# A change to a kernel

A Trainium2 kernel in raw Bass. Each change is traced through the code before it is run; then its result is given, and at the end why.

## The inputs

From the reference program:

~~~python
kernel_name = 'mk_gnn_preln_d4_gnn_r32_c52d49'
~~~

The reference program's inputs, by name, type and shape:

~~~text
x: float32 [3125, 64]
src: int32 [53125]
dst: int32 [53125]
edge_attr_64: float32 [53125, 64]
edge_attr_8: float32 [53125, 8]
edge_type_64: int32 [53125]
edge_weight: float32 [53125]
L0_gnn_relation_emb: float32 [64, 64]
L0_gnn_W: float32 [128, 64]
L1_gnn_Wk1: float32 [64, 64]
L1_gnn_Wk2: float32 [64, 64]
L1_gnn_Wk3: float32 [64, 576]
L1_gnn_Wv1: float32 [64, 64]
L1_gnn_Wv2: float32 [64, 64]
L1_gnn_Wv3: float32 [64, 576]
L1_gnn_W_logit: float32 [128, 4]
L1_gnn_W_out: float32 [576, 64]
L2_gnn_W1: float32 [64, 64]
L2_gnn_b1: float32 [64]
L2_gnn_gamma: float32 [64]
L2_gnn_beta: float32 [64]
L2_gnn_W2: float32 [64, 64]
L2_gnn_b2: float32 [64]
L3_gnn_W_self: float32 [64, 64]
L3_gnn_b_self: float32 [64]
L3_gnn_W_neigh: float32 [64, 64]
L3_gnn_b_neigh: float32 [64]
L3_gnn_W_var: float32 [64, 64]
L3_gnn_b_var: float32 [64]
~~~

## The kernel

This version passes the check below. Parts that the changes do not touch are left out, as marked.

~~~python
import concourse.bass as bass
from concourse import mybir
from contextlib import ExitStack
F32 = mybir.dt.float32
I32 = mybir.dt.int32
BF16 = mybir.dt.bfloat16
ALU = mybir.AluOpType
ACT = mybir.ActivationFunctionType
AX = mybir.AxisListType
ds = bass.ds
PE, DVE, ACTIVATION, SP = (mybir.EngineType.PE, mybir.EngineType.DVE, mybir.EngineType.Activation,
                           mybir.EngineType.SP)
N, E, D = 3125, 53125, 64
P = 128
BLOCKS = -(-N // P)
NP = BLOCKS * P
TILES = -(-E // P)
STEPS = TILES + BLOCKS - 1
U = 4
GROUPS = STEPS // U
RING = 2
ITERS = GROUPS // RING
DEEP = 5
# ... lines 24 to 26 left out
Q = 110
W = 4 * P
EPAD = E + P + 123
# ... lines 30 to 32 left out
BANK = 512
EPS = 1e-5
CLEAR = 3 * 488
HELD = 11
CHUNKS = [(f, min(BANK, NP - f)) for f in range(0, NP, BANK)]
# ... lines 38 to 42 left out
        self.sb, self.pb, self.sem, self.a, self.out, self.ctx = sb, pb, sem, a, out, ctx
# ... lines 44 to 47 left out
    def __init__(self, eng, sem, base=0):
        self.eng, self.sem, self.base, self.n = eng, sem, base, 0
# ... lines 50 to 53 left out
    def link(self, ins):
        self.inc(ins)
        self.eng.wait_ge(self.sem, self.base + self.n)
# ... lines 57 to 60 left out
def some(nc, engine, row, at, n, max_val):
    return nc.values_load_multi_w_load_instructions(
        row[0:1, ds(at, n)], engines=[engine], min_val=0, max_val=max_val,
        skip_runtime_bounds_check_because="the tables are sums of 0 / 1 over the blocks, clamped to the edges")[1]
def blocks_at(nc, engine, blk, g, groups=1):
    return some(nc, engine, blk[:, 0, :], g * U, U * groups, BLOCKS - 1)
def split3(nc, c, name, x):
    parts = c.sb(name + "parts", [P, BLOCKS, 3, D], BF16, c.layer)
    s_v = c.sem(name + "v")
    with nc.sbuf_tensor(name + "rest", [P, BLOCKS, D], F32) as rest, nc.Block(name) as block:
        @block.vector
        def _(dve):
            V = nc.vector
            v = Chain(dve, s_v)
            v.link(V.tensor_copy(parts[:, :, 0, :], x[:]))
            v.link(V.tensor_tensor(rest[:], x[:], parts[:, :, 0, :], ALU.subtract))
            v.link(V.tensor_copy(parts[:, :, 1, :], rest[:]))
            v.link(V.tensor_tensor(parts[:, :, 2, :], rest[:], parts[:, :, 1, :], ALU.subtract))
# ... lines 79 to 81 left out
        last = T.matmul(out, onehot, parts[:, ds(blk, 1), j, :].rearrange("p a d -> p (a d)"), start=(j == 0),
                        stop=(j == 2))
    return last
def columns_at(nc, engine, blk, g, groups=1):
    return some(nc, engine, blk[:, 1, :], g * U, U * groups, 4 * BANK - AGG)
def program(nc, a, out):
    with ExitStack() as ctx:
        def sb(name, shape, dt=F32, stack=ctx):
            return stack.enter_context(nc.sbuf_tensor(name, shape, dt))
        def pb(name, shape, stack):
            return stack.enter_context(nc.psum_tensor(name, shape, F32))
        used = []
        def sem(name):
            used.append(nc.alloc_semaphore(name))
            return used[-1]
# ... lines 97 to 105 left out
        c.ident = sb("ident", [P, P])
        c.ones = sb("ones", [P, P])
        c.zeros = sb("zeros", [P, BANK])
# ... lines 109 to 113 left out
        c.edge0 = sb("edge0", [1, STEPS + 3 * U], I32)
# ... lines 115 to 117 left out
        rows = nc.dram_tensor("rows", (NP, D), F32, kind="Internal").ap()
        c.rows_flat, c.rows = rows, rows.rearrange("(b p) d -> p b d", p=P)
        c.blkD = sb("blkD", [1, 2, STEPS + RING * U], I32)
        c.blkS = sb("blkS", [1, 2, STEPS + RING * U], I32)
        c.prevD2 = sb("prevD2", [1, STEPS], I32)
# ... lines 123 to 130 stand in the diff
        c.val_dram = nc.dram_tensor("val_dram", (P, STEPS * 9), F32, kind="Internal").ap()
        c.recS_dram = nc.dram_tensor("recS_dram", (P * STEPS, 4), I32, kind="Internal").ap()
        c.adj = nc.dram_tensor("adj", (P * ITERS * CLEAR, 1), F32, kind="Internal").ap()
        c.entry, c.entryI = c.recS[:, 0:STEPS, 3].bitcast(F32), c.recS[:, 0:STEPS, 0]
        c.table = nc.dram_tensor("table", (NP, 2 * D), F32, kind="Internal").ap()
# ... lines 136 to 152 left out
def blocks_of(ps, width):
    for j in range(4):
        n = min(7, BLOCKS - 7 * j)
        yield (slice(7 * j, 7 * j + n),
               ps[:, j * BANK:j * BANK + n * AGG].rearrange("p (b f) -> p b f", f=AGG)[:, :, 0:width])
def segment_exp(nc, c, name, L, pen, heads, rows=None):
    st = ExitStack()
    sb, pb, sem = c.sb, c.pb, c.sem
    with st:
        X = sb(name + "X", [Q, heads, W], F32, st)
        F = sb(name + "F", [Q, W], F32, st)
# ... lines 164 to 178 left out
        block = st.enter_context(nc.Block(name))
        if rows is not None:
            @block.sync
            def _(sp):
                sp.dma_start(X[:], rows).then_inc(s_in, 16)
# ... lines 184 to 220 left out
        def _(act):
            for n in range(heads):
                act.wait_ge(s_m, n + 1)
                nc.scalar.activation(X[:, n, :], X[:, n, :], ACT.Exp).then_inc(s_ex, 1)
        @block.tensor
        def _(pe):
# ... lines 227 to 231 left out
            for n in range(heads):
# ... lines 233 to 236 left out
                pe.wait_ge(s_e, n + 1)
                T.transpose(ps_e[:, 0, :], F[:, W - 1:W], c.ident[0:Q, 0:Q])
                T.transpose(ps_e[:, 1, :], B[:, 0:1], c.ident[0:Q, 0:Q]).then_inc(s_er, 1)
                pe.wait_ge(s_cr, n + 1)
                T.transpose(ps_c[:, 0:1], carry[:, 0, 0:Q], c.ident[0:1, 0:1])
                T.transpose(ps_c[:, 1:2], carry[:, 1, 2:Q + 2], c.ident[0:1, 0:1]).then_inc(s_cc, 1)
                pe.wait_ge(s_ex, n + 1)
                for j in range(4):
                    last = T.transpose(ps_b[:, j, :], X[:, n, j * P:(j + 1) * P], c.ident[0:Q, 0:Q])
                last.then_inc(s_b, 1)
def weighted_sums(nc, c, name, order, G, EX, ps):
    st = ExitStack()
    sb, sem = c.sb, c.sem
    loc, blk = (c.locD, c.blkD) if order == "dst" else (c.locS, c.blkS)
# ... lines 251 to 258 stand in the diff
            V = nc.vector
            with dve.Fori(0, GROUPS // DEEP) as i:
                for h in range(DEEP):
                    g = i * DEEP + h
                    dve.wait_ge(s_used, g + 1)
                    V.tensor_tensor(H[h][:], bc(c.iota[:, None, :], [P, U, P]),
                                    bc(loc[:, ds(g * U, U)].unsqueeze(2), [P, U, P]), ALU.is_equal).then_inc(s_h, 1)
                    V.tensor_tensor(Y[h][:, :, 0:D], G[:, ds(g * U, U), :], bc(EX[:, ds(g * U, U), :], [P, U, D]),
                                    ALU.mult).then_inc(s_y, 1)
        @block.scalar
        def _(act):
            with act.Fori(0, GROUPS // DEEP) as i:
                for h in range(DEEP):
# ... lines 272 to 292 stand in the diff
    sb, pb, sem, a = c.sb, c.pb, c.sem, c.a
    st = ExitStack()
    full = [P, BLOCKS, D]
    with st:
        G = sb("l0G", [P, STEPS, D], F32, st)
        L = sb("l0L", [P, STEPS, 1], F32, st)
# ... lines 299 to 343 left out
            def _(act):
                act.wait_ge(s_q, 1)
                nc.scalar.activation(t.s[:], t.s[:], ACT.Sqrt).then_inc(s_r, 1)
            @block.tensor
            def _(pe):
                pe.wait_ge(s_w, 32)
                nc.tensor.matmul(ps_rw[:, 0:D], WT[:, 0:D], relT[:], start=True, stop=True)
                nc.tensor.matmul(ps_rw[:, D:2 * D], WT[:, D:2 * D], relT[:], start=True, stop=True).then_inc(s_rw, 1)
        for hop in range(2):
# ... lines 353 to 359 stand in the diff
                    @block.vector
# ... lines 361 to 368 stand in the diff
                        v.link(V.reciprocal(t.s[:], t.s[:]))
                        v.link(V.tensor_tensor(agg[:, :, 0:D], agg[:, :, 0:D], bc(t.s[:].unsqueeze(2), full), ALU.mult))
                        v.link(V.tensor_tensor(emb[:], emb[:], agg[:, :, 0:D], ALU.add))
# ... lines 372 to 382 left out
                    def _(act):
                        act.wait_ge(s_q, 1)
                        nc.scalar.activation(t.s[:], t.s[:], ACT.Sqrt).then_inc(s_r, 1)
def layer0_tables(nc, c, name, emb, T1, parts, RW):
    sb, pb, sem = c.sb, c.pb, c.sem
    with ExitStack() as st:
        rows = sb(name + "rows", [P, BLOCKS, 2 * D], F32, st)
# ... lines 390 to 392 left out
        s_t = sem(name + "t"); s_c = sem(name + "c"); s_m = sem(name + "m"); s_v = sem(name + "v"); s_o = sem(name + "o")
        groups = [(b, min(4, BLOCKS - b)) for b in range(0, BLOCKS, 4)]
        block = st.enter_context(nc.Block(name))
# ... lines 396 to 411 left out
        def _(act):
            for j, (b, n) in enumerate(groups):
                act.wait_ge(s_t, j + 1)
                if j >= 2:
                    act.wait_ge(s_m, j - 1)
                nc.scalar.copy(eT[j % 2][:, 0:n * P], ps_t[j % 2][:, 0:n * P]).then_inc(s_c, 1)
# ... lines 418 to 432 left out
        def _(sp):
            sp.wait_ge(s_v, 1 + 2 * len(groups))
            sp.dma_start(c.table.rearrange("(b p) f -> p b f", p=P), rows[:]).then_inc(s_o, 16)
            sp.wait_ge(s_o, 16)
def layer0_logits(nc, c, name, G, L, T1, typ, W1, W2, K3, hop):
    sb, pb, sem, a = c.sb, c.pb, c.sem, c.a
    base = hop * ITERS
    with ExitStack() as st:
        R = [sb(f"{name}R{h}", [P, U, 2 * D], F32, st) for h in range(RING)]
# ... lines 442 to 449 left out
        ea, gv = ea_gv[0:D, :], ea_gv[D:P, :]
        u = sb(name + "u", [P, 4, W], F32, st)
        kk = sb(name + "kk", [P, W], F32, st)
# ... lines 453 to 457 left out
        s_g = [sem(f"{name}g{h}") for h in range(RING)]; s_loc = [sem(f"{name}loc{h}") for h in range(RING)]
        s_ht = sem(name + "ht"); s_s = sem(name + "s"); s_used = sem(name + "used"); s_keep = sem(name + "keep")
        s_v = sem(name + "v"); s_clear = sem(name + "clear")
# ... lines 461 to 466 stand in the diff
            for g in range(GROUPS):
                h = g % RING
                if g >= RING:
                    pool.wait_ge(s_used, g - 1)
                    pool.wait_ge(s_keep, g - 1)
                for k in range(U):
                    nc.gpsimd.indirect_dma_start(
                        out=R[h][:, k, :], out_offset=None, in_=c.table,
                        in_offset=bass.IndirectOffsetOnAxis(ap=c.recS[:, g * U + k, 1:2], axis=0)).then_inc(s_g[h], 16)
        @block.sync
        def _(sp):
# ... lines 478 to 531 stand in the diff
                A.activation(gk[:], ps_g[:], ACT.Gelu_apprx_tanh).then_inc(s_a2, 1)
# ... lines 533 to 553 stand in the diff
            def turned_onehot(h, loads):
                dve.wait_ge(s_loc[h], loads * 16)
                V.tensor_scalar(HT[h][:], loc[h][:], c.iota_p[:, 0:1], None, ALU.is_equal).then_inc(s_ht, 1)
            def outer(i):
                dve.wait_ge(s_a2, i + 1)
                dve.wait_ge(s_sh, (i + 1) * 32)
                for n in range(4):
                    V.tensor_tensor(u[:, n, :], u[:, n, :], gk[:], ALU.mult).then_inc(s_u, 1)
            def scores(i, h):
# ... lines 563 to 568 left out
                dve.wait_ge(s_g[h], (i + 1) * (16 * U))
                V.tensor_tensor(S[:], ps_s[h], R[h][:, :, D:], ALU.add).then_inc(s_used, 1)
                dve.wait_ge(s_used, g + 1)
                v.link(V.tensor_tensor(S[:], S[:], one[:], ALU.mult))
                v.link(V.tensor_reduce(e[:], S[:], AX.X, ALU.add))
                v.link(V.scalar_tensor_tensor(L[:, ds(g * U, U), 0], e[:], 0.2, e[:], ALU.mult, ALU.max))
# ... lines 575 to 583 stand in the diff
            def first_layer(n):
                pe.wait_ge(s_ea, (n + 1) * (16 * U))
                T.matmul(ps_m[:], W1[:], ea, start=True, stop=True).then_inc(s_m1, 1)
# ... lines 587 to 590 left out
            def key_rows(i, read):
                if read:
                    pe.wait_ge(s_kc, i)
# ... lines 594 to 599 left out
                last.then_inc(s_kd, 1)
            def source_scores(g, h, blk, read):
                pe.wait_ge(s_ht, g + RING + 1)
                if read:
                    pe.wait_ge(s_used, g - 1)
                for k in range(U):
                    last = rows_of_slots(T, ps_s[h][:, k, :], HT[h][:, k * P:(k + 1) * P], T1, blk[k])
                last.then_inc(s_s, 1)
            def iteration(i):
# ... lines 609 to 617 stand in the diff
            first_layer(1)
            iteration(0)
            with pe.Fori(1, ITERS) as i:
                iteration(i)
def node_linear(nc, c, name, terms, dest, bias, add):
    sb, pb, sem = c.sb, c.pb, c.sem
    n_t = len(terms)
    with ExitStack() as st:
# ... lines 626 to 628 left out
        s_t = sem(name + "t"); s_c = sem(name + "c"); s_m = sem(name + "m"); s_v = sem(name + "v")
        groups = [(b, min(4, BLOCKS - b)) for b in range(0, BLOCKS, 4)]
        block = st.enter_context(nc.Block(name))
        @block.tensor
        def _(pe):
            q = 0
            for j, (b, n) in enumerate(groups):
                for X, _ in terms:
                    if q >= 2:
                        pe.wait_ge(s_c, q - 1)
# ... lines 639 to 651 left out
        def _(act):
            q = 0
            for j, (b, n) in enumerate(groups):
                if j >= 2:
                    act.wait_ge(s_m, j - 1)
                for i in range(n_t):
                    act.wait_ge(s_t, q + 1)
                    nc.scalar.copy(eT[j % 2][:, i, 0:n * P], ps_t[q % 2][:, 0:n * P]).then_inc(s_c, 1)
                    q += 1
# ... lines 661 to 675 left out
    sem = c.sem
# ... lines 677 to 690 left out
        def _(act):
            act.wait_ge(s_q, 1)
            nc.scalar.activation(t.s[:], t.s[:], ACT.Sqrt).then_inc(s_r, 1)
        @block.sync
        def _(sp):
            sp.wait_ge(s_h, 1)
            sp.dma_start(c.rows, h[:]).then_inc(s_o, 16)
            sp.wait_ge(s_o, 16)
def layer2(nc, c):
    sb, sem, a = c.sb, c.sem, c.a
    full = [P, BLOCKS, D]
    st = ExitStack()
    with st:
        A = [sb(f"l2A{j}", [P, NP], F32, st) for j in range(HELD)]
# ... lines 705 to 717 left out
            def _(sp):
                for j in range(HELD):
                    sp.dma_start(A[j][:], rows_of[j]).then_inc(s_A[j], 16)
# ... lines 721 to 754 left out
            def _(act):
                act.wait_ge(s_q, 1)
                nc.scalar.activation(t.s[:], t.s[:], ACT.Sqrt).then_inc(s_r, 1)
# ... lines 758 to 783 left out
            def _(act):
                act.wait_ge(s_q, 1)
                nc.scalar.activation(mean[:], mean[:], ACT.Sqrt).then_inc(s_r, 1)
            @block.tensor
            def _(pe):
                for j in range(2):
                    pe.wait_ge(s_s, j + 1)
                    nc.tensor.matmul(ps[:, j, :], c.ones[:], sums[:], start=True, stop=True).then_inc(s_m, 1)
        matrix_product(nc, c, "l2c1", 1, A, s_A, rows_of, h, Wt[1], dinv, c.x, None)
def matrix_product(nc, c, name, conv, A, s_A, rows_of, h, Wt, dinv, dest, bias):
    sb, pb, sem = c.sb, c.pb, c.sem
# ... lines 795 to 801 left out
        ps = pb(name + "ps", [P, len(CHUNKS) * BANK], st)
        ps_o = [pb(name + "ps_o", [P, BANK], st)[:, 0:4 * D], ps[:, 0:4 * D]]
        ps_o = [o.rearrange("p (u d) -> p u d", u=4) for o in ps_o]
        s_used = sem(name + "used"); s_sum = sem(name + "sum"); s_ct = sem(name + "ct"); s_o = sem(name + "o")
        s_x = sem(name + "x")
        block = st.enter_context(nc.Block(name))
        @block.sync
        def _(sp):
            for n in range(HELD, BLOCKS):
                b, j, _ = use[n]
                sp.wait_ge(s_used, n - HELD + 1)
                sp.dma_start(A[j][:], rows_of[b]).then_inc(s_A[j], 16)
# ... lines 814 to 847 left out
        def _(act):
            for q, (f, w) in enumerate(CHUNKS):
                act.wait_ge(s_sum, q + 1)
                nc.scalar.copy(oT[:, f:f + w], ps[:, f:f + w]).then_inc(s_ct, 1)
        @block.vector
        def _(dve):
            V = nc.vector
            for q, (b, n) in enumerate(groups):
                dve.wait_ge(s_o, q + 1)
                for k in range(n):
                    V.scalar_tensor_tensor(dest[:, b + k, :], ps_o[q % 2][:, k, :], dinv[:, b + k:b + k + 1],
                                           dest[:, b + k, :] if bias is None else bias, ALU.mult, ALU.add
                                           ).then_inc(s_x, 1)
# ... lines 861 to 869 left out
def layer3(nc, c):
    sb, sem, a = c.sb, c.sem, c.a
    full = [P, BLOCKS, D]
    st = ExitStack()
    with st:
        src = sb("l3src", [P, STEPS + U], I32, st)
        h = sb("l3h", full, F32, st)
        G = sb("l3G", [P, STEPS, D], F32, st)
        L = sb("l3L", [P, STEPS, 1], F32, st)
# ... lines 879 to 883 left out
        agg = sb("l3agg", [P, BLOCKS, D + 1], F32, st)
        s_in = sem("l3_in"); s_v = sem("l3_v")
        with nc.Block("l3_start") as block:
            @block.sync
            def _(sp):
                sp.dma_start(src[:], c.src_dram).then_inc(s_in, 16)
                for i, k in enumerate(("self", "neigh", "var")):
                    sp.dma_start(Wt[i][:], a[f"l3_WT_{k}"]).then_inc(s_in, 16)
                    sp.dma_start(row[:, i, :], a[f"l3_b_{k}"].partition_broadcast(P)).then_inc(s_in, 16)
                sp.wait_ge(s_in, 16 * 7)
            @block.vector
            def _(dve):
                v = Chain(dve, s_v)
                dve.wait_ge(s_in, 16 * 7)
                for i in (1, 2):
                    v.link(nc.vector.tensor_tensor(row[:, 0, :], row[:, 0, :], row[:, i, :], ALU.add))
        norm_and_table(nc, c, "l3n", h, t)
        with ExitStack() as c.layer, nc.psum_tensor("l3ps1", [P, 28, 2 * D], F32) as ps:
# ... lines 902 to 904 left out
            with nc.Block("l3_sums") as block:
                @block.vector
                def _(dve):
                    v = Chain(dve, s_v)
                    v.link(nc.vector.tensor_copy(mean[:, 0:16, :], ps[:, 0:16, 0:D]))
                    v.link(nc.vector.tensor_copy(square[:, 0:16, :], ps[:, 0:16, D:2 * D]))
                @block.scalar
                def _(act):
# ... lines 913 to 919 stand in the diff
                @block.vector
                def _(dve):
# ... lines 922 to 925 left out
                    v.link(V.tensor_tensor(mean[:], mean[:], bc(t.s[:].unsqueeze(2), full), ALU.mult))
# ... lines 927 to 934 stand in the diff
                    v.link(V.reciprocal(t.s[:], t.s[:]))
                    v.link(V.tensor_tensor(agg[:, :, 0:D], agg[:, :, 0:D], bc(t.s[:].unsqueeze(2), full), ALU.mult))
        node_linear(nc, c, "l3w", [(h, Wt[0]), (agg, Wt[1]), (t.w, Wt[2])], c.x, row[:, 0, :], True)
def layer3_logits(nc, c, src, x, G, L, ps):
    sb, pb, sem = c.sb, c.pb, c.sem
    name = "l3a"
    with ExitStack() as st:
        Z = [sb(f"{name}Z{h}", [P, U, 2 * D], F32, st) for h in range(RING)]
        H = [sb(f"{name}H{h}", [P, U, P], F32, st) for h in range(RING)]
# ... lines 944 to 948 left out
        s_g = [sem(f"{name}g{h}") for h in range(RING)]
        s_loc = [sem(f"{name}loc{h}") for h in range(RING)]
        s_h = sem(name + "h"); s_ht = sem(name + "ht"); s_q = sem(name + "q")
        s_used = sem(name + "used"); s_v = sem(name + "v"); s_sum = sem(name + "sum")
        s_sq = sem(name + "sq")
        block = st.enter_context(nc.Block(name))
        @block.gpsimd
        def _(pool):
            for g in range(GROUPS):
                h = g % RING
                if g >= RING:
                    pool.wait_ge(s_g[h], (g // RING) * (16 * U))
                for k in range(g * U, (g + 1) * U):
                    nc.gpsimd.indirect_dma_start(
                        out=G[:, k, :], out_offset=None, in_=c.rows_flat,
                        in_offset=bass.IndirectOffsetOnAxis(ap=src[:, k:k + 1], axis=0)).then_inc(s_g[h], 16)
        @block.sync
        def _(sp):
            def node_rows(g, h):
                sp.wait_ge(s_ht, g + 1)
                sp.dma_start(loc[h][:], c.loc_dram[ds(g * W, W)].partition_broadcast(P)).then_inc(s_loc[h], 16)
            node_rows(0, 0)
            with sp.Fori(0, ITERS) as i:
                for h in range(RING):
                    node_rows(i * RING + (h + 1), (h + 1) % RING)
            sp.wait_ge(s_loc[0], 16 * (ITERS + 1))
        @block.scalar
        def _(act):
            A = nc.scalar
            with act.Fori(0, ITERS) as i:
                for h in range(RING):
# ... lines 980 to 982 left out
                    rows = G[:, ds(g * U, U), :]
# ... lines 984 to 1040 left out
HEADS = 4
HEAD_D = [(max(0, (F1 // HEADS * n - D) // 8), (F1 // HEADS * (n + 1) - D) // 8) for n in range(HEADS)]
OUTER = 8 * D
M1 = F1 + HEADS + 1
MPAD = M1 + 1
def layer1(nc, c):
    sb, sem, a = c.sb, c.sem, c.a
    full = [P, BLOCKS, D]
    G = nc.dram_tensor("l1_G", (P, STEPS * D), F32, kind="Internal").ap()
    hidden = c.hidden
    st = ExitStack()
    with st:
        src = sb("l1src", [P, STEPS + U], I32, st)
        val = sb("l1val", [P, STEPS, 9], F32, st)
        L = sb("l1L", [P, STEPS, HEADS], F32, st)
# ... lines 1056 to 1061 left out
            def _(sp):
                sp.dma_start(src[:], c.src_dram).then_inc(s_in, 16)
                sp.dma_start(val[:].rearrange("p s f -> p (s f)"), c.val_dram).then_inc(s_in, 16)
                sp.dma_start(Wl[:], a["l1_W_logit"]).then_inc(s_in, 16)
                for b in range(2):
                    sp.dma_start(V3[b * D:(b + 1) * D, 0:OUTER], a["l1_Wv3"][:, D:F1]).then_inc(s_in, 16)
                    sp.dma_start(V3[b * D:(b + 1) * D, OUTER:F1], a["l1_Wv3"][:, 0:D]).then_inc(s_in, 16)
                sp.wait_ge(s_in, 16 * 7)
# ... lines 1070 to 1078 left out
        with nc.sbuf_tensor("l1pos", [P, STEPS, HEADS], F32) as pos, nc.Block("l1_weights") as block:
# ... lines 1080 to 1090 left out
            def _(act):
                act.wait_ge(s_q, 1)
                nc.scalar.activation(L[:], L[:], ACT.Sqrt).then_inc(s_r, 1)
# ... lines 1094 to 1096 left out
def layer1_logits(nc, c, src, x, L, G, Wl):
    sb, pb, sem, a = c.sb, c.pb, c.sem, c.a
    name = "l1a"
    with ExitStack() as st:
        R = [sb(f"{name}R{h}", [P, U, D], F32, st) for h in range(RING)]
        loc = [sb(f"{name}loc{h}", [P, W], F32, st) for h in range(RING)]
        HT = [sb(f"{name}HT{h}", [P, W], BF16, st) for h in range(RING)]
        kk = [sb(f"{name}kk{h}", [P, W], F32, st) for h in range(RING)]
# ... lines 1105 to 1108 left out
        ps_l = [pb(f"{name}ps_l{h}", [P, BANK], st)[:, 0:U * HEADS].rearrange("p (u n) -> p u n", u=U) for h in range(RING)]
        s_g = [sem(f"{name}g{h}") for h in range(RING)]; s_G = [sem(f"{name}G{h}") for h in range(RING)]
        s_loc = [sem(f"{name}loc{h}") for h in range(RING)]; s_kk = [sem(f"{name}kk{h}") for h in range(RING)]
        s_ht = sem(name + "ht"); s_q = sem(name + "q"); s_z = sem(name + "z"); s_t = sem(name + "t")
        s_sc = sem(name + "sc"); s_l = sem(name + "l"); s_L = sem(name + "L")
        block = st.enter_context(nc.Block(name))
        @block.gpsimd
        def _(pool):
            for g in range(GROUPS):
                h = g % RING
                if g >= RING:
                    pool.wait_ge(s_z, g - 1)
                    pool.wait_ge(s_G[h], (g // RING) * 16)
                for k in range(U):
                    nc.gpsimd.indirect_dma_start(
                        out=R[h][:, k, :], out_offset=None, in_=c.rows_flat,
                        in_offset=bass.IndirectOffsetOnAxis(ap=src[:, g * U + k:g * U + k + 1], axis=0)).then_inc(s_g[h], 16)
        @block.sync
        def _(sp):
            def node_rows(g, h):
                sp.wait_ge(s_ht, g + 1)
                sp.dma_start(loc[h][:], c.loc_dram[ds(g * W, W)].partition_broadcast(P)).then_inc(s_loc[h], 16)
# ... lines 1131 to 1165 stand in the diff
            def turned_onehot(h, loads):
                dve.wait_ge(s_loc[h], loads * 16)
                V.tensor_scalar(HT[h][:], loc[h][:], c.iota_p[:, 0:1], None, ALU.is_equal).then_inc(s_ht, 1)
            def product(g, i, h, read):
                dve.wait_ge(s_q, g + 1)
                dve.wait_ge(s_g[h], (i + 1) * (16 * U))
                if read:
                    dve.wait_ge(s_t, g - 1)
                V.tensor_tensor(z[h][:], bc(ps_q[h][:, :, None, :], [P, U, 2, D]), bc(R[h][:, :, None, :], [P, U, 2, D]),
                                ALU.mult).then_inc(s_z, 1)
            def scal(g, i, h):
                dve.wait_ge(s_t, g + 1)
                dve.wait_ge(s_kk[h], (i + 1) * 16)
                dve.wait_ge(s_l, g + 1)
                V.tensor_tensor(scT[h][:], ps_z[h][:], kk[h][:], ALU.mult).then_inc(s_sc, 1)
# ... lines 1181 to 1200 left out
        def _(pe):
# ... lines 1202 to 1226 left out
            with pe.Fori(1, ITERS) as i:
                g = i * RING
                both = blocks_at(nc, PE, c.blkD, g, RING)
# ... lines 1230 to 1239 left out
    sb, pb, sem, a = c.sb, c.pb, c.sem, c.a
# ... lines 1241 to 1243 left out
        R = [sb(f"{name}R{h}", [P, U, D], F32, st) for h in range(RING)]
        H = [sb(f"{name}H{h}", [P, U, P], F32, st) for h in range(RING)]
# ... lines 1246 to 1248 left out
        Y = [sb(f"{name}Y{h}", [P, U, MPAD], F32, st) for h in range(RING)]
# ... lines 1250 to 1252 left out
        s_h = sem(name + "h"); s_k = sem(name + "k"); s_v = sem(name + "v"); s_we = sem(name + "we")
        s_d = sem(name + "d"); s_seg = sem(name + "seg"); s_acc = sem(name + "acc"); s_x = sem(name + "x")
        s_z = sem(name + "z"); s_xs = sem(name + "xs"); s_xq = sem(name + "xq")
# ... lines 1256 to 1258 left out
        block = st.enter_context(nc.Block(name))
# ... lines 1260 to 1406 left out
    sb, pb, sem, a = c.sb, c.pb, c.sem, c.a
# ... lines 1408 to 1420 left out
        block = st.enter_context(nc.Block(name))
        @block.sync
        def _(sp):
            sp.dma_start(Wo[:, 0:4, :], a["l1_W_out"][D:F1, :].rearrange("(c p) o -> p c o", p=P)).then_inc(s_in, 16)
            sp.dma_start(Wo[0:D, 4, :], a["l1_W_out"][0:D, :]).then_inc(s_in, 16)
# ... lines 1426 to 1444 left out
        def _(act):
            act.wait_ge(s_q, 1)
            nc.scalar.activation(z[:], z[:], ACT.Sqrt).then_inc(s_r, 1)
            for b in range(BLOCKS):
                act.wait_ge(s_t, b + 1)
                if b >= 2:
                    act.wait_ge(s_o, b - 1)
                nc.scalar.copy(aT[b % 2][:, 0:4, :], ps_t[b % 2][:]).then_inc(s_c, 1)
                nc.scalar.copy(aT[b % 2][0:D, 4, :], ps_u[b % 2]).then_inc(s_c, 1)
# ... lines 1454 to 1478 left out
        def _(sp):
            sp.dma_start(c.out.rearrange("(b p) d -> p b d", p=P), c.x[:]).then_inc(s_out, 16)
            sp.wait_ge(s_out, 16)
def prepare(nc, c):
    st, banks = ExitStack(), ExitStack()
    sb, pb, sem, a = c.sb, c.pb, c.sem, c.a
    NB = BLOCKS
    with st:
        recD = sb("recD", [P, STEPS + U, 4], I32, st)
        frecD = sb("frecD", [P, STEPS, 9], F32, st)
# ... lines 1489 to 1504 left out
        blk = sb("blk", [P, 2, STEPS], F32, st)
        off = sb("off", [P, STEPS], F32, st)
        seven = sb("seven", [P, 2, STEPS], F32, st)
        before = sb("before", [P, P], F32, st)
        after = sb("after", [P, P], F32, st)
# ... lines 1510 to 1537 left out
        s_cs = sem("p_cnt_copied"); s_base = sem("p_base")
        s_oh = sem("p_onehots"); s_new = sem("p_new_counts"); s_C = sem("p_counts_set")
# ... lines 1540 to 1547 stand in the diff
        def _(sp):
            sp.dma_start(srcI[:], a["edges_by_partition"]).then_inc(s_in, 16)
# ... lines 1550 to 1554 left out
            rows = a["src_by_tile"]
            def values(g):
                e0 = some(nc, SP, c.edge0, g * U, U, E)
                for k in range(U):
                    sp.dma_start(frecD[:, ds(g * U + k, 1), :].rearrange("p a f -> p (a f)"),
                                 a["edge_values"][ds(e0[k], P), :]).then_inc(s_frec, 16)
# ... lines 1561 to 1607 left out
            for h in range(RING):
                pool.wait_ge(s_sc[h], TITERS * U * 16)
# ... lines 1610 to 1621 stand in the diff
                for k in range(U):
# ... lines 1623 to 1635 stand in the diff
            V = nc.vector
            v.link(V.memset(c.recS[:], 0))
# ... lines 1638 to 1690 left out
            with dve.Fori(0, TITERS) as i:
                for h in range(RING):
                    at = i * (RING * U) + h * U
# ... lines 1694 to 1816 left out
                    last.then_inc(s_selr, 1)
                    new_counts(g + 1, (h + 1) % RING)
# ... lines 1819 to 1824 stand in the diff
    with st:
# ... lines 1826 to 1829 left out
        ps_key = [pb(f"ps_key{o}", [Q, BANK], st) for o in range(2)]
# ... lines 1831 to 1835 left out
        s_out = sem("k_out"); s_srcc = sem("k_srcs"); s_rs = sem("k_records"); s_v = sem("k_v"); s_key = sem("k_key"); s_t = sem("k_turned")
        s_c = sem("k_copied"); s_prev = sem("k_prev"); s_pen = sem("k_pen"); s_nxt = sem("k_next")
        block = st.enter_context(nc.Block("slots"))
        @block.sync
        def _(sp):
            sp.dma_start(c.recS[:, 0:STEPS, :].rearrange("p s f -> p (s f)"),
                         c.recS_dram.rearrange("(p s) f -> p (s f)", p=P)).then_inc(s_rs, 16)
            sp.dma_start(c.val_dram, frecD[:].rearrange("p s f -> p (s f)")).then_inc(s_out, 16)
# ... lines 1844 to 1852 left out
        def _(act):
            for o in range(2):
                act.wait_ge(s_lt, o + 1)
                nc.scalar.copy(LT[o][:], ps_loc[o][:]).then_inc(s_ltc, 1)
# ... lines 1857 to 1881 left out
        def _(pe):
# ... lines 1883 to 1888 left out
            for o, pen in ((0, c.penD), (1, c.penS)):
                pe.wait_ge(s_key, o + 1)
                for j in range(4):
                    last = T.transpose(ps_key[o][:, j * P:(j + 1) * P], key[:, o, j:STEPS:4], c.ident[:])
                last.then_inc(s_t, 1)
            for o, pen in ((0, c.penD), (1, c.penS)):
                pe.wait_ge(s_c, o + 1)
# ... lines 1896 to 1901 stand in the diff
    with ExitStack() as st:
# ... lines 1903 to 1913 left out
        last = sb(name + "last", [P, STEPS], F32, st)
# ... lines 1915 to 1921 left out
        ps_l = pb(name + "ps_l", [P, 4, Q], st)
# ... lines 1923 to 1926 left out
        s_l = sem(name + "l"); s_f = sem(name + "f"); s_lq = sem(name + "lq"); s_spare = sem(name + "spare")
        block = st.enter_context(nc.Block("matrix_entries"))
        @block.gpsimd
        def _(pool):
            nc.gpsimd.iota(spare[:], pattern=[[P, STEPS]], base=NP * NP, channel_multiplier=1,
                           allow_small_or_imprecise_dtypes=True).then_inc(s_spare, 1)
# ... lines 1933 to 2000 left out
def kernel(**inputs):
# ... lines 2002 to 2010 left out
    arrays = {
        "edges_by_partition": np.pad(by_p, ((0, 0), (0, TPAD - TILES), (0, 0))),
        "dst_by_partition": np.pad(dst, (0, full), constant_values=NP - 1).reshape(P, TILES),
        "src_by_tile": np.pad(by_p[:, :, 0].T, ((0, TPAD - TILES), (0, 0))).reshape(-1),
        "edges": np.stack([np.pad(v, (0, EPAD - E), constant_values=w)
                           for v, w in ((src, 0), (dst, NONE), (typ, 0), (src, 0))], 1),
        "edge_values": np.pad(np.concatenate([f["edge_weight"][:, None], f["edge_attr_8"]], 1),
# ... lines 2018 to 2024 stand in the diff
        **{"l3_WT_" + k: f["L3_gnn_W_" + k].T for k in ("self", "neigh", "var")},
        **{"l3_b_" + k: f["L3_gnn_b_" + k] for k in ("self", "neigh", "var")},
        "x": np.pad(f["x"], ((0, NP - N), (0, 0))),
    }
    nc = bacc.Bacc("TRN2", target_bir_lowering=False, num_devices=1)
    arrays = {k: np.ascontiguousarray(v) for k, v in arrays.items()}
# ... lines 2031 to 2036 left out
~~~

## The check

Each version is built for the chip and then run in the instruction-level simulator with its race detector on. The run must end, and the outputs must be finite and agree with the reference within bounds. A version can fail by a data race, a semaphore race, a deadlock, NaN or inf, wrong values, a read of memory that it has not written, or a refusal by the build. The simulator fills memory that was never written with NaN and refuses most reads of bytes that still belong to an earlier tile.

## Change 1, to the kernel above

~~~diff
--- before.py
+++ after.py
@@ -123,8 +123,7 @@
         c.x = sb("x", [P, BLOCKS, D])
         c.src_dram = nc.dram_tensor("src_dram", (P, STEPS + U), I32, kind="Internal").ap()
         c.locS_dram = nc.dram_tensor("locS_dram", ((STEPS + U) * P,), F32, kind="Internal").ap()
-        c.sh2_all = nc.dram_tensor("sh2_all", (8, EPAD), F32, kind="Internal").ap()
-        c.sh2 = nc.dram_tensor("sh2", (8, (STEPS + U) * P), F32, kind="Internal").ap()
+        c.sh2 = nc.dram_tensor("sh2", (8, (STEPS + 2 * U) * P), F32, kind="Internal").ap()
         c.keys = nc.dram_tensor("keys", (P, STEPS * P), F32, kind="Internal").ap()
         c.hidden = nc.dram_tensor("hidden", (D, (STEPS + U) * P), F32, kind="Internal").ap()
         c.loc_dram = nc.dram_tensor("loc_dram", ((STEPS + U) * P,), F32, kind="Internal").ap()
@@ -251,8 +250,8 @@
     F = D + 1
     with st:
         H = [sb(f"{name}H{h}", [P, U, P], F32, st) for h in range(DEEP)]
-        Y = [sb(f"{name}Y{h}", [P, U, F], F32, st) for h in range(DEEP)]
-        s_h = sem(name + "h"); s_y = sem(name + "y"); s_e = sem(name + "e"); s_used = sem(name + "used")
+        Y = [sb(f"{name}Y{h}", [P, U, P], F32, st) for h in range(DEEP)]
+        s_h = sem(name + "h"); s_y = sem(name + "y"); s_e = sem(name + "e"); s_used = sem(name + "used"); s_z = sem(name + "z")
         block = st.enter_context(nc.Block(name))
         @block.vector
         def _(dve):
@@ -272,21 +271,26 @@
                     g = i * DEEP + h
                     act.wait_ge(s_used, g + 1)
                     nc.scalar.copy(Y[h][:, :, D:F], EX[:, ds(g * U, U), :]).then_inc(s_e, 1)
+        @block.gpsimd
+        def _(pool):
+            for h in range(DEEP):
+                nc.gpsimd.memset(Y[h][:, :, F:P], 0.0).then_inc(s_z, 1)
         @block.tensor
         def _(pe):
             T = nc.tensor
             pe.sem_inc(s_used, DEEP)
-            for j in range(16):
-                T.matmul(ps[:, (j % 4) * BANK:(j % 4 + 1) * BANK], c.zeros[:, 0:P], c.zeros[:], start=True, stop=True)
+            for j in range(14):
+                T.matmul(ps[:, 4 * (j % 7):4 * (j % 7 + 1), :], c.zeros[:, 0:P], c.zeros[:], start=True, stop=True)
+            pe.wait_ge(s_z, DEEP)
             with pe.Fori(0, GROUPS // DEEP) as i:
                 for h in range(DEEP):
                     g = i * DEEP + h
-                    cols = columns_at(nc, PE, blk, g)
+                    at = blocks_at(nc, PE, blk, g)
                     pe.wait_ge(s_h, g + 1)
                     pe.wait_ge(s_y, g + 1)
                     pe.wait_ge(s_e, g + 1)
                     for k in range(U):
-                        last = T.matmul(ps[:, ds(cols[k], F)], H[h][:, k, :], Y[h][:, k, :], start=False, stop=True,
+                        last = T.matmul(ps[:, ds(at[k], 1), :].rearrange("p a f -> p (a f)"), H[h][:, k, :], Y[h][:, k, :], start=False, stop=True,
                                         skip_group_check=True)
                     last.then_inc(s_used, 1)
 def layer0(nc, c):
@@ -353,7 +357,7 @@
             layer0_tables(nc, c, f"l0t{hop}", emb, t.w, T1, RW)
             layer0_logits(nc, c, f"l0a{hop}", G, L, T1, typ, K.s, K.w, K3, hop)
             segment_exp(nc, c, f"l0e{hop}", L, c.penS, 1)
-            with nc.psum_tensor(f"l0ps{hop}", [P, 4 * BANK], F32) as ps:
+            with nc.psum_tensor(f"l0ps{hop}", [P, 28, P], F32) as ps:
                 weighted_sums(nc, c, f"l0s{hop}", "src", G, L, ps)
                 s_v = sem(f"l0u{hop}"); s_q = sem(f"l0q{hop}"); s_r = sem(f"l0r{hop}")
                 with nc.sbuf_tensor(f"l0agg{hop}", [P, BLOCKS, D + 1], F32) as agg, nc.Block(f"l0_update{hop}") as block:
@@ -361,8 +365,7 @@
                     def _(dve):
                         V = nc.vector
                         v = Chain(dve, s_v)
-                        for b, view in blocks_of(ps, D + 1):
-                            v.link(V.tensor_copy(agg[:, b, :], view))
+                        v.link(V.tensor_copy(agg[:], ps[:, 0:BLOCKS, 0:D + 1]))
                         den = agg[:, :, D:D + 1]
                         v.link(V.tensor_scalar(t.s[:].unsqueeze(2), den, 0.0, None, ALU.is_equal))
                         v.link(V.tensor_tensor(t.s[:].unsqueeze(2), den, t.s[:].unsqueeze(2), ALU.add))
@@ -461,6 +464,7 @@
         s_ea = sem(name + "ea"); s_sh = sem(name + "sh"); s_m1 = sem(name + "m1"); s_a1 = sem(name + "a1")
         s_m2 = sem(name + "m2"); s_a2 = sem(name + "a2"); s_av = sem(name + "av"); s_u = sem(name + "u")
         s_kd = sem(name + "kd"); s_kc = sem(name + "kc"); s_ks = sem(name + "ks"); s_hs = sem(name + "hs")
+        clear = c.adj.rearrange("(p f) a -> p (f a)", p=P)
         block = st.enter_context(nc.Block(name))
         @block.gpsimd
         def _(pool):
@@ -478,54 +482,33 @@
             def source_rows(g, h):
                 sp.wait_ge(s_ht, g + 1)
                 sp.dma_start(loc[h][:], c.locS_dram[ds(g * W, W)].partition_broadcast(P)).then_inc(s_loc[h], 16)
-            def edges(n):
-                e0 = some(nc, SP, c.edge0, (base + n) * U, U, E)
-                for k in range(U):
-                    sp.dma_start(ea[:, k * P:(k + 1) * P], a["l1_edges"][:, ds(e0[k], P)]).then_inc(s_ea, 16)
-            def harmonics(n):
-                rows = c.sh2[:, ds((base + n) * W, W)]
-                for b in range(2):
-                    sp.dma_start(u[b * D:(b + 1) * D, :, :], rows[b:8:2, :].partition_broadcast(D)).then_inc(s_sh, 16)
-            def iteration(i):
+            source_rows(0, 0)
+            with sp.Fori(0, ITERS) as i:
                 source_rows(i * RING + 1, 1)
-                sp.wait_ge(s_kd, i + 1)
-                harmonics(i + 1)
-                sp.wait_ge(s_kc, i + 1)
-                sp.dma_start(c.keys[:, ds((base + i) * W, W)], kk[:]).then_inc(s_ks, 16)
-                sp.wait_ge(s_av, i + 2)
-                sp.dma_start(c.hidden[:, ds((base + i + 1) * W, W)], gv).then_inc(s_hs, 16)
+                source_rows(i * RING + 2, 0)
                 if hop == 0:
                     sp.dma_start(clear[:, ds(i * CLEAR, CLEAR)].rearrange("p (a f) -> p a f", a=3),
                                  bc(c.zeros[:, None, 0:CLEAR // 3], [P, 3, CLEAR // 3])).then_inc(s_clear, 16)
-                sp.wait_ge(s_m1, i + 3)
-                edges(i + 3)
-                source_rows(i * RING + 2, 0)
-            clear = c.adj.rearrange("(p f) a -> p (f a)", p=P)
-            source_rows(0, 0)
-            edges(0)
-            harmonics(0)
-            for n in range(1, 3):
-                sp.wait_ge(s_m1, n)
-                edges(n)
-            sp.wait_ge(s_av, 1)
-            sp.dma_start(c.hidden[:, base * W:(base + 1) * W], gv).then_inc(s_hs, 16)
-            with sp.Fori(0, ITERS) as i:
-                iteration(i)
-            sp.wait_ge(s_ks, 16 * ITERS)
-            sp.wait_ge(s_hs, 16 * (ITERS + 1))
-            sp.wait_ge(s_sh, 32 * (ITERS + 1))
-            sp.wait_ge(s_ea, 16 * U * (ITERS + 3))
             sp.wait_ge(s_loc[0], 16 * (ITERS + 1))
             if hop == 0:
                 sp.wait_ge(s_clear, 16 * ITERS)
         @block.scalar
         def _(act):
             A = nc.scalar
+            def edges(n):
+                e0 = some(nc, ACTIVATION, c.edge0, (base + n) * U, U, E)
+                for k in range(U):
+                    act.dma_start(ea[:, k * P:(k + 1) * P], a["l1_edges"][:, ds(e0[k], P)]).then_inc(s_ea, 16)
+            def harmonics(n):
+                rows = c.sh2[:, ds((base + n) * W, W)]
+                for b in range(2):
+                    act.dma_start(u[b * D:(b + 1) * D, :, :], rows[b:8:2, :].partition_broadcast(D)).then_inc(s_sh, 16)
             def keep(i, h):
                 act.wait_ge(s_g[h], (i + 1) * (16 * U))
                 A.copy(G[:, ds((i * RING + h) * U, U), :], R[h][:, :, 0:D]).then_inc(s_keep, 1)
             def first_gelu(n):
                 act.wait_ge(s_m1, n + 1)
+                edges(n + 1)
                 A.activation(g1[:], ps_m[:], ACT.Gelu_apprx_tanh).then_inc(s_a1, 1)
             def second_gelu(n, again):
                 act.wait_ge(s_m2, n + 1)
@@ -533,21 +516,35 @@
                 if again:
                     act.wait_ge(s_hs, n * 16)
                 A.activation(gv, ps_v, ACT.Gelu_apprx_tanh).then_inc(s_av, 1)
+            def keep_hidden(n):
+                act.wait_ge(s_av, n + 1)
+                act.dma_start(c.hidden[:, ds((base + n) * W, W)], gv).then_inc(s_hs, 16)
             def iteration(i):
                 keep(i, 0)
                 act.wait_ge(s_kd, i + 1)
+                harmonics(i + 1)
                 if not isinstance(i, int):
                     act.wait_ge(s_ks, i * 16)
                 A.copy(kk[:], ps_k[:]).then_inc(s_kc, 1)
                 second_gelu(i + 1, True)
+                act.wait_ge(s_kc, i + 1)
+                act.dma_start(c.keys[:, ds((base + i) * W, W)], kk[:]).then_inc(s_ks, 16)
                 first_gelu(i + 2)
+                keep_hidden(i + 1)
                 keep(i, 1)
+            edges(0)
+            harmonics(0)
             first_gelu(0)
             second_gelu(0, False)
             first_gelu(1)
+            keep_hidden(0)
             iteration(0)
             with act.Fori(1, ITERS) as i:
                 iteration(i)
+            act.wait_ge(s_ks, 16 * ITERS)
+            act.wait_ge(s_hs, 16 * (ITERS + 1))
+            act.wait_ge(s_sh, 32 * (ITERS + 1))
+            act.wait_ge(s_ea, 16 * U * (ITERS + 3))
         @block.vector
         def _(dve):
             V = nc.vector
@@ -575,9 +572,9 @@
             dve.sem_inc(s_ht, RING)
             turned_onehot(0, 1)
             with dve.Fori(0, ITERS) as i:
+                scores(i, 0)
                 outer(i)
-                for h in range(RING):
-                    scores(i, h)
+                scores(i, 1)
         @block.tensor
         def _(pe):
             T = nc.tensor
@@ -609,9 +606,9 @@
                 read = not isinstance(i, int)
                 both = blocks_at(nc, PE, c.blkS, i * RING, RING)
                 source_scores(i * RING, 0, both[0:U], read)
+                source_scores(i * RING + 1, 1, both[U:], read)
                 key_rows(i, read)
                 second_layer(i + 1)
-                source_scores(i * RING + 1, 1, both[U:], read)
                 first_layer(i + 2)
             first_layer(0)
             second_layer(0)
@@ -913,7 +910,7 @@
                     nc.scalar.copy(mean[:, 16:BLOCKS, :], ps[:, 16:BLOCKS, 0:D]).then_inc(s_a, 1)
                     nc.scalar.copy(square[:, 16:BLOCKS, :], ps[:, 16:BLOCKS, D:2 * D]).then_inc(s_a, 1)
         segment_exp(nc, c, "l3e", L, c.penD, 1)
-        with nc.psum_tensor("l3ps2", [P, 4 * BANK], F32) as ps:
+        with nc.psum_tensor("l3ps2", [P, 28, P], F32) as ps:
             weighted_sums(nc, c, "l3s", "dst", G, L, ps)
             s_v = sem("l3f_v")
             with nc.Block("l3_node") as block:
@@ -927,8 +924,7 @@
                     v.link(V.tensor_tensor(square[:], square[:], bc(t.s[:].unsqueeze(2), full), ALU.mult))
                     v.link(V.tensor_tensor(t.w[:], mean[:], mean[:], ALU.mult))
                     v.link(V.tensor_tensor(t.w[:], square[:], t.w[:], ALU.subtract))
-                    for b, view in blocks_of(ps, D + 1):
-                        v.link(V.tensor_copy(agg[:, b, :], view))
+                    v.link(V.tensor_copy(agg[:], ps[:, 0:BLOCKS, 0:D + 1]))
                     den = agg[:, :, D:D + 1]
                     v.link(V.tensor_scalar(t.s[:].unsqueeze(2), den, 0.0, None, ALU.is_equal))
                     v.link(V.tensor_tensor(t.s[:].unsqueeze(2), den, t.s[:].unsqueeze(2), ALU.add))
@@ -1131,35 +1127,35 @@
             def key_rows(g, h):
                 sp.wait_ge(s_sc, g + 1)
                 sp.dma_start(kk[h][:], c.keys[:, ds(g * W, W)]).then_inc(s_kk[h], 16)
-            def keep(i, h):
-                sp.wait_ge(s_g[h], (i + 1) * (16 * U))
-                sp.dma_start(G[:, ds((i * RING + h) * (U * D), U * D)], R[h][:].rearrange("p u d -> p (u d)")
-                             ).then_inc(s_G[h], 16)
             node_rows(0, 0)
-            key_rows(0, 0)
-            key_rows(1, 1)
-            node_rows(1, 1)
-            keep(0, 0)
-            node_rows(2, 0)
-            keep(0, 1)
-            with sp.Fori(1, ITERS) as i:
+            with sp.Fori(0, ITERS) as i:
                 g = i * RING
+                node_rows(g + 1, 1)
                 key_rows(g, 0)
-                node_rows(g + 1, 1)
-                keep(i, 0)
+                node_rows(g + 2, 0)
                 key_rows(g + 1, 1)
-                node_rows(g + 2, 0)
-                keep(i, 1)
-            for h in range(RING):
-                sp.wait_ge(s_G[h], 16 * ITERS)
             sp.wait_ge(s_loc[0], 16 * (ITERS + 1))
         @block.scalar
         def _(act):
-            with act.Fori(0, ITERS) as i:
-                for h in range(RING):
-                    g = i * RING + h
-                    act.wait_ge(s_l, g + RING + 1)
-                    nc.scalar.copy(L[:, ds(g * U, U), :], ps_l[h]).then_inc(s_L, 1)
+            def keep_logits(g, h):
+                act.wait_ge(s_l, g + RING + 1)
+                nc.scalar.copy(L[:, ds(g * U, U), :], ps_l[h]).then_inc(s_L, 1)
+            def keep_rows(i, h):
+                act.wait_ge(s_g[h], (i + 1) * (16 * U))
+                act.dma_start(G[:, ds((i * RING + h) * (U * D), U * D)], R[h][:].rearrange("p u d -> p (u d)")
+                              ).then_inc(s_G[h], 16)
+            keep_rows(0, 0)
+            keep_rows(0, 1)
+            with act.Fori(1, ITERS) as i:
+                g = i * RING
+                keep_rows(i, 0)
+                keep_logits(g - 2, 0)
+                keep_rows(i, 1)
+                keep_logits(g - 1, 1)
+            for h in range(RING):
+                keep_logits(GROUPS - RING + h, h)
+            for h in range(RING):
+                act.wait_ge(s_G[h], 16 * ITERS)
         @block.vector
         def _(dve):
             V = nc.vector
@@ -1540,8 +1536,6 @@
         s_selr = sem("p_sel_ready"); s_idx = sem("p_idx"); s_vl = sem("p_vl"); s_ht = sem("p_turned_onehots")
         s_row = [sem(f"p_row{h}") for h in range(RING)]
         s_rowu = sem("p_row_used")
-        s_sh = sem("p_harmonics"); s_sq = sem("p_squares"); s_shc = sem("p_squares_by_tile")
-        squares = sb("squares", [P, 8 * EPAD // P], F32, st)
         s_sc = [sem(f"p_scatter{h}") for h in range(RING)]
         block = banks.enter_context(nc.Block("prepare"))
         @block.sync
@@ -1610,12 +1604,6 @@
         CONSTS = 9
         @block.scalar
         def _(act):
-            flat = [x.rearrange("s e -> (s e)").rearrange("(p f) -> p f", p=P) for x in (a["l1_harmonics"], c.sh2_all)]
-            act.dma_start(squares[:], flat[0]).then_inc(s_sh, 16)
-            act.wait_ge(s_sh, 16)
-            nc.scalar.activation(squares[:], squares[:], ACT.Square).then_inc(s_sq, 1)
-            act.wait_ge(s_sq, 1)
-            act.dma_start(flat[1], squares[:]).then_inc(s_sh, 16)
             act.wait_ge(s_off, 1)
             with act.Fori(0, GROUPS) as g:
                 e0 = some(nc, ACTIVATION, c.edge0, g * U, U, E)
@@ -1623,13 +1611,7 @@
                     s = g * U + k
                     act.dma_start(recD[:, ds(s, 1), :].rearrange("p a f -> p (a f)"),
                                   a["edges"][ds(e0[k], P), :]).then_inc(s_rec, 16)
-            act.wait_ge(s_sh, 32)
-            with act.Fori(0, GROUPS + 1) as g:
-                e0 = some(nc, ACTIVATION, c.edge0, g * U, U, E)
-                for k in range(U):
-                    act.dma_start(c.sh2[:, ds((g * U + k) * P, P)], c.sh2_all[:, ds(e0[k], P)]).then_inc(s_shc, 16)
             act.wait_ge(s_rec, 16 * STEPS)
-            act.wait_ge(s_shc, 16 * (STEPS + U))
         @block.vector
         def _(dve):
             v = Chain(dve, s_v)
@@ -1819,6 +1801,7 @@
         banks.close()
         slots(nc, c, blk, prev, nxt, recD, frecD)
         matrix_entries(nc, c, prev, nxt)
+        harmonic_rows(nc, c, frecD)
 def slots(nc, c, blk, prev, nxt, recD, frecD):
     st = ExitStack()
     sb, pb, sem = c.sb, c.pb, c.sem
@@ -1896,6 +1879,51 @@
                 T.matmul(ps_edge[:, o:o + 1], prev[0:Q, 0:Q], KT[:, o, W:W + 1], start=True, stop=True).then_inc(s_prev, 1)
                 pe.wait_ge(s_pen, o + 1)
                 T.matmul(ps_edge[:, 2 + o:3 + o], nxt[0:Q, 0:Q], pen[:, 0:1], start=True, stop=True).then_inc(s_nxt, 1)
+def harmonic_rows(nc, c, frecD):
+    sb, pb, sem = c.sb, c.pb, c.sem
+    name = "hr"
+    QUADS = 7
+    with ExitStack() as st:
+        sq = sb(name + "sq", [P, 4 * QUADS, 8, 16], F32, st)
+        rows = [sb(f"{name}rows{j}", [P, 4, P], F32, st) for j in range(2)]
+        ps = [pb(f"{name}ps{j}", [P, 4, P], st) for j in range(2)]
+        s_sq = sem(name + "sq"); s_pad = sem(name + "pad"); s_t = sem(name + "t"); s_c = sem(name + "c"); s_o = [sem(f"{name}o{j}") for j in range(2)]
+        block = st.enter_context(nc.Block("harmonic_rows"))
+        @block.vector
+        def _(dve):
+            V = nc.vector
+            V.memset(sq[:, 27, :, 8:16], 0.0).then_inc(s_pad, 1)
+            for m in range(QUADS):
+                dve.wait_ge(s_t, m + 1)
+                if m >= 2:
+                    dve.wait_ge(s_o[m % 2], (m // 2) * (16 * 8))
+                V.tensor_copy(rows[m % 2][:], ps[m % 2][:]).then_inc(s_c, 1)
+        @block.scalar
+        def _(act):
+            A = nc.scalar
+            for q in range(28):
+                n = min(16, STEPS - 16 * q)
+                A.activation(sq[:, q, :, 0:n].rearrange("p s t -> p t s"), frecD[:, 16 * q:16 * q + n, 1:9], ACT.Square
+                             ).then_inc(s_sq, 1)
+        @block.tensor
+        def _(pe):
+            pe.wait_ge(s_pad, 1)
+            for m in range(QUADS):
+                pe.wait_ge(s_sq, 4 * (m + 1))
+                if m >= 2:
+                    pe.wait_ge(s_c, m - 1)
+                for j in range(4):
+                    last = nc.tensor.transpose(ps[m % 2][:, j, :], sq[:, 4 * m + j, :, :].rearrange("p s t -> p (s t)"), c.ident[:])
+                last.then_inc(s_t, 1)
+        @block.sync
+        def _(sp):
+            for m in range(QUADS):
+                sp.wait_ge(s_c, m + 1)
+                for s in range(8):
+                    sp.dma_start(c.sh2[s, m * 64 * P:(m + 1) * 64 * P].rearrange("(q t e) -> t q e", q=4, t=16),
+                                 rows[m % 2][16 * s:16 * (s + 1), :, :]).then_inc(s_o[m % 2], 16)
+            sp.wait_ge(s_o[0], 4 * 8 * 16)
+            sp.wait_ge(s_o[1], 3 * 8 * 16)
 def matrix_entries(nc, c, prev, nxt):
     sb, pb, sem = c.sb, c.pb, c.sem
     name = "me"
@@ -2018,7 +2046,6 @@
                               ((0, EPAD - E), (0, 0))),
         "l0_WT": f["L0_gnn_W"].T,
         "l0_relT": f["L0_gnn_relation_emb"].T,
-        "l1_harmonics": np.pad(f["edge_attr_8"], ((0, EPAD - E), (0, 0))).T,
         "l1_edges": np.pad(f["edge_attr_64"], ((0, EPAD - E), (0, 0))).T,
         **{"l1_" + k: f["L1_gnn_" + k] for k in ("Wk1", "Wk2", "Wk3", "Wv1", "Wv2", "Wv3", "W_logit", "W_out")},
         **{"l2_" + k: f["L2_gnn_" + k] for k in ("W1", "b1", "gamma", "beta", "W2", "b2")},
~~~

### Trace

1. Hunks in order.
 - `sh2_all` is dropped and `sh2` becomes (8, 448*128).
 - `weighted_sums`: `Y` widens to P, with `s_z`, a Pool memset, `ps` as [P, 28, P], 14 zeroing matmuls and a block index from `blocks_at`.
 - `l0ps`/`l3ps2` are reshaped, and one copy fills `agg`.
 - `layer0_logits`: the `edges`, `harmonics`, `keys` and `hidden` DMAs move from SP to ACT. `clear` moves up, DVE runs `scores(i, 0)` before `outer(i)`, and PE runs both `source_scores` before `key_rows`.
 - `layer1_logits`: the G stores move to ACT and SP's order changes.
 - `prepare` loses the squares. `harmonic_rows` is new, and the `l1_harmonics` input goes.

2. Sizes: BLOCKS 25, STEPS 440, GROUPS 110, ITERS 55, W 512. Does any `sh2` read run past what is written? `harmonic_rows` writes m*64 to (m+1)*64 steps for m 0..6, which is 448 steps. The largest read is `harmonics(55)` in hop 1: (55+55)*512 = 56320 to 56832, or 444 steps. It is inside.

3. Content of `sh2`. For q=27, n = 440-432 = 8. ACT fills t 0:8 and `V.memset(sq[:, 27, :, 8:16], 0.0)` fills the rest, with PE waiting on `s_pad`. All of `sq` is written, and the two writers are disjoint. The transpose puts row 16s+t, column e into `ps[:, j, :]`. The destination "(q t e) -> t q e" is step m*64+16q+t, matching 4m+j with j=q. `frecD[..., 1:9]` comes from `edge_values` at `edge0`, columns `edge_attr_8`. Those are the values the removed path squared at the same `e0`. Code between its load and this use is partly left out, but `slots` stores the same `frecD` as `val_dram`.

4. Its semaphores. m=2: PE waits `s_c` 1, so copy 0 is complete. DVE waits `s_o[0]` 128, all eight DMAs of m=0. m=6: `s_o[0]` 384 is three rounds. The end waits are 512 and 384, against 4 and 3 rounds of 128. Each wait covers every DMA then issued on that semaphore, so partial increments cannot satisfy it early. `ps` tiles are one 2048-byte bank each, so PE writing one while DVE reads the other cannot collide.

5. `weighted_sums` PSUM. 28*512 B = 14336 B, seven banks. A block is 512 B and four fill a bank, so `ds(at[k], 1)` never crosses one. Are the has_written bits right? Zeroing matmuls cover 4*(j%7) to +4, each a whole bank, with start=True; no start=True follows. By the Trainium skill's PSUM page the bits are then set on all columns, and the later start=False matmuls add to zeros. Index 24 at most leaves 0:25 for `agg`, whose shape [P,25,65] equals the view.

6. `Y` columns: DVE writes 0:64, ACT 64:65 and Pool 65:128 once. Could PE meet unwritten bytes? `pe.wait_ge(s_z, DEEP)` needs all five memsets, and nobody rewrites those columns. The memset is to SBUF, legal on Pool.

7. SBUF: `Y` grows 5040 B to 10240, and H+Y is 20480. In `layer0_logits` the visible R 4096, u 8192, kk 2048, ea_gv 2048, loc 4096 and HT 2048 already make 22528 beside G. In layer 3 the logits phase has Z, H and loc at 12288 plus `parts` 9600. Growth stays under those phases. PSUM's seven banks fit even with one more tile live. `harmonic_rows` adds 18432 B, late in `prepare`, while `squares` gives back 13344; the full total cannot be formed.

8. ACT in `layer0_logits`, first trips. `edges(0)` gives `s_ea` 64 and `harmonics(0)` gives `s_sh` 32. `first_gelu(0)` waits `s_m1` 1 before `edges(1)`, so PE has read `ea`. `first_gelu(1)` waits 2 and issues `edges(2)`. `keep_hidden(0)` waits `s_av` 1. iteration(0): `s_kd` 1 precedes `harmonics(1)`, so the reads of `u` are done. `second_gelu(1)` waits `s_hs` 16, and the keys store waits `s_kc` 1. Do ACT-issued DMAs overtake ACT writes? Both stores wait on the writer's semaphore. Last: `edges(57)` at base 55 reads `edge0` 448:452, its exact size 452. Totals are 58 edges, 56 harmonics, 56 hidden and 55 keys, equal to the final waits.

9. Middle trip i: the kk copy waits `s_ks` i*16 and gv waits `s_hs` (i+1)*16, so one DMA is in flight on each. gk(i+1) follows `s_kd` i+1, hence follows `outer(i)`. The g1 rewrite follows `s_m2` i+2.

10. Does the new DVE/PE order deadlock? Does `source_scores(2i+1)` still get its one-hot? PE `source_scores(2i+1)` needs `s_ht` 2i+4, the one-hot made in `scores(i, 0)`, which DVE now runs first; that in turn needs `source_scores(2i)`, SP's load of `loc[1]` and gather 2i. Had `outer(i)` stayed first it would need `s_a2` i+1 from ACT's iteration i-1, also available. `key_rows(i)` then follows `outer(i)`. Gather 2i+1 needs `s_keep` 2i, from `keep(i-1, 1)`. ACT waits `s_m1` i+3 from `first_layer(i+2)`, whose edges were issued a trip earlier. The chain advances. Lines 563 to 568 are left out but unchanged; `scores(i-1, 1)` reads the product of `source_scores(2i-1)` before HT[1] is rewritten.

11. SP there: `source_rows(1,1)` waits 2, `(2,0)` waits 3, both reachable. `s_loc[0]` gets 56 loads. Clears are disjoint and waited in full.

12. `layer1_logits` SP: node(g+1) then key(g). key(g) now waits behind one-hot g-1, which `scal(g)` needs anyway; no cycle.

13. ACT there: `keep_rows(i, 0)` needs gather 2i, which needs product 2i-2 and the store of 2i-2. `keep_logits(2i-2)` comes next. PE reusing `ps_l` for g=2i needs that copy, whose predecessors concern only earlier products. `keep_rows(i, 1)` needs product 2i-1, not blocked by any later logits copy. The loop copies 0..107, the tail 108 and 109. `s_G[h]` has one DMA in flight, and 55 at the end.

14. Weighing: no fault is found. The riskiest new access is ACT's reload of `u` and `ea` under PE, closed by `act.wait_ge(s_kd, i + 1)` and `act.wait_ge(s_m1, n + 1)`. Residual doubt lies in omitted lines and builder checks on the reshaped matmul output. The forecast is that the version passes.

Verdict before the run: it passes the check (chance of passing: 83 in 100).

### Result

The version passed the check. It also gave the right result on a Trainium2 chip.

## Why change 1 passed

A near version failed with a semaphore race:

~~~text
SemaphoreRace: PE (I-1548) waits for semaphore $158 hrsq >= 5, which can be met by Activation (I-1517) (incremented it to 1), DVE (I-1495) (incremented it to 2), Activation (I-1518) (incremented it to 3), Activation (I-1519) (incremented it to 4), Activation (I-1520) (incremented it to 5) and also by Activation (I-1517) (incremented it to 1), Activation (I-1518) (incremented it to 3), Activation (I-1519) (incremented it to 4), Activation (I-1520) (incremented it to 5), Activation (I-1521) (incremented it to 6), Activation (I-1522) (incremented it to 7), Activation (I-1523) (incremented it to 8), Activation (I-1524) (incremented it to 9), Activation (I-1525) (incremented it to 10), Activation [cut]
~~~

From that version to this one:

~~~diff
--- before.py
+++ after.py
@@ -1888,10 +1888,10 @@
         rows = [sb(f"{name}rows{j}", [P, 4, P], F32, st) for j in range(2)]
         ps = [pb(f"{name}ps{j}", [P, 4, P], st) for j in range(2)]
-        s_sq = sem(name + "sq"); s_t = sem(name + "t"); s_c = sem(name + "c"); s_o = [sem(f"{name}o{j}") for j in range(2)]
+        s_sq = sem(name + "sq"); s_pad = sem(name + "pad"); s_t = sem(name + "t"); s_c = sem(name + "c"); s_o = [sem(f"{name}o{j}") for j in range(2)]
         block = st.enter_context(nc.Block("harmonic_rows"))
         @block.vector
         def _(dve):
             V = nc.vector
-            V.memset(sq[:, 27, :, 8:16], 0.0).then_inc(s_sq, 1)
+            V.memset(sq[:, 27, :, 8:16], 0.0).then_inc(s_pad, 1)
             for m in range(QUADS):
                 dve.wait_ge(s_t, m + 1)
@@ -1908,6 +1908,7 @@
         @block.tensor
         def _(pe):
+            pe.wait_ge(s_pad, 1)
             for m in range(QUADS):
-                pe.wait_ge(s_sq, 1 + 4 * (m + 1))
+                pe.wait_ge(s_sq, 4 * (m + 1))
                 if m >= 2:
                     pe.wait_ge(s_c, m - 1)
~~~

The easiest place to break is the join of two producers before PE in `harmonic_rows`. ACT adds 28 increments to `s_sq`, and DVE zeroes `sq[:, 27, :, 8:16]`. This version counts the memset on `s_pad`. PE runs `pe.wait_ge(s_pad, 1)` once, then `pe.wait_ge(s_sq, 4 * (m + 1))`, so each threshold is met only by ACT's ordered increments: 4 for m = 0, 28 for m = 6.

In the near version the memset also incremented `s_sq`, and PE waited for `1 + 4 * (m + 1)`, which is 5 for m = 0. The message lists both ways to reach 5: four ACT increments plus DVE's, or increments by Activation alone. A passed wait therefore did not show that the memset had finished. The message shows the rule at work: a wait is refused when an increment that it did not count is ordered neither after the wait nor after the increments that it counted and can be what meets the wait in place of one of them, as the memset's is here.

By the code, the near version's data would still be covered. The first four squares are done at either 5, and the last wait of 29 needs all 28 squares and the memset, before `q` = 27 is read. The refusal thus concerns the ambiguous count; the near version on a chip is not run. The passing version was also right on the chip.

The trace in hindsight. The forecast was right. Steps 3 and 4 came closest: step 3 names the `s_pad` wait, but step 4 checks `s_c` and `s_o` and never asks who increments `s_sq`. Step 14 names the `u` and `ea` reloads as riskiest instead.

Step 7 is false in "the visible R 4096, u 8192, kk 2048, ea_gv 2048, loc 4096 and HT 2048": in `layer0_logits` the declarations of `ea_gv`, `loc` and `HT` are left out, so only 14336 of the 22528 bytes are printed.

Steps 7, 9, 10 and 12 rest partly on left-out lines: tile shapes, the reads behind `s_kd`, the middle of `scores`, and layer 1's starting increments. The result settles that this build fits, that the new orders do not hang and that the reshaped matmul output is accepted.

To carry over. When a new block makes one engine wait for work from two unordered engines, check that every increment a wait does not count is ordered after that wait or after the increments that it counts; here a separate semaphore for the one-time memset did that.
